# A change to a kernel

A Trainium2 kernel in raw Bass. Each change is traced through the code before it is run; then its result is given, and at the end why.

## The inputs

From the reference program:

~~~python
kernel_name = 'mk_perceiver_d1_seqx_r4_2d76fa'
~~~

The reference program's inputs, by name, type and shape:

~~~text
x: float32 [64, 32, 256]
ctx_1024: float32 [64, 257, 256]
L0_xattn_w_q: float32 [256, 1024]
L0_xattn_w_k: float32 [256, 1024]
L0_xattn_w_v: float32 [256, 1024]
L0_xattn_w_o: float32 [1024, 256]
L0_attn_Wq: float32 [256, 256]
L0_attn_Wk: float32 [256, 256]
L0_attn_Wv: float32 [256, 256]
L0_attn_Wo: float32 [256, 256]
L0_attn_bo: float32 [256]
L0_ffn_w_gate: float32 [704, 256]
L0_ffn_w_up: float32 [704, 256]
L0_ffn_w_down: float32 [256, 704]
~~~

## The kernel

This version passes the check below. Parts that the changes do not touch are left out, as marked.

~~~python
from contextlib import ExitStack
import concourse.bass as bass
from concourse import mybir
P = 128
ALU = mybir.AluOpType
ACT = mybir.ActivationFunctionType
F32 = mybir.dt.float32
U32 = mybir.dt.uint32
BF16 = mybir.dt.bfloat16
AX_X = mybir.AxisListType.X
LN_EPS = 1e-5
MASK_ADD = -10000.0
# ... lines 13 to 20 left out
class Chain:
    def __init__(self, eng, sem, per_tile):
        self.eng, self.sem, self.per_tile = eng, sem, per_tile
    def begin(self, tile):
        self.base, self.n = tile * self.per_tile, 0
    def __call__(self, ins):
        self.n += 1
        assert self.n <= self.per_tile
        ins.then_inc(self.sem, 1)
        self.eng.wait_ge(self.sem, self.base + self.n)
    def later(self, ins):
        self.n += 1
        ins.then_inc(self.sem, 1)
    def sync(self):
        self.eng.wait_ge(self.sem, self.base + self.n)
    def end(self):
        assert self.n == self.per_tile, (self.n, self.per_tile)
def perceiver_layer(nc, x, ctx_1024, xw_q, xw_k, xw_v, xw_o, sw_q, sw_k, sw_v, sw_o, sb_o,
                    w_gate, w_up, w_down, out):
    B, SQ, D = x.shape
    SK = ctx_1024.shape[1]
    XI = xw_q.shape[1]
    F = w_gate.shape[0]
    H = 16
    XD, SD = XI // H, D // H
    N = B * SQ
    T = N // P
    BT = P // SQ
    KD = D // P
    XP = XI // P
    FC = -(-F // P)
    FR = F - (FC - 1) * P
    NB, FB = D // QBLK, F // QBLK
# ... lines 54 to 56 left out
    HT = P // SD
    with ExitStack() as ctx:
        def sb(name, shape, dt=F32):
            return ctx.enter_context(nc.sbuf_tensor(name, shape, dt))
# ... lines 61 to 70 stand in the diff
        ident = sb("ident", [P, P])
        xwq = sb("xwq", [P, KD, XI])
        xwk = sb("xwk", [P, KD, XI])
        xwv = sb("xwv", [P, KD, XI])
        xwo = sb("xwo", [P, XP, D])
        swq, swk, swv, swo = (sb(n, [P, KD, D]) for n in ("swq", "swk", "swv", "swo"))
        bo_rows = sb("bo_rows", [P, D])
        wgT = sb("wgT", [P, KD, F])
        wuT = sb("wuT", [P, KD, F])
        wdT = sb("wdT", [P, FC, D])
        neg_half = sb("neg_half", [P, T])
        key_mask = sb("key_mask", [P, SK])
# ... lines 83 to 88 stand in the diff
        NS = T - 1 - W0
        WB = -(-NBLK // NS)
        WS = WB * QBLK
        w_raw = sb("w_raw", [P, NS * WS])
        w_cur, w_pow, w_xn = sb("w_cur", [P, WS]), sb("w_pow", [P, WS]), sb("w_xn", [P, WS])
        w_amax, w_scale, w_inv = sb("w_amax", [P, WB]), sb("w_scale", [P, WB]), sb("w_inv", [P, WB])
        s_dw, s_wq = sem("weight_steps"), sem("weight_slice_quantised")
        needs_all_keys = sb("needs_all_keys", [P, 1], mybir.dt.int32)
        n_stats, n_mv, n_ve, n_rstd = sb("n_stats", [P, T, 6]), sb("n_mv", [P, T, 2]), sb("n_ve", [P, T]), \
            sb("n_rstd", [P, T])
        n_shift = sb("n_shift", [P, T])
        a_v = sb("a_v", [P, H, SD + 1])
        f_hqT = sb("f_hqT", [P, FC, P])
        s_load, s_known = sem("later_weights_loaded"), sem("needs_all_keys_known")
        s_clear = sem("pads_cleared")
# ... lines 104 to 111 left out
        for at, dst in ((w_gate_at, wgT), (w_up_at, wuT)):
# ... lines 113 to 124 left out
        def statistics(part, step):
# ... lines 126 to 129 left out
            nc.vector.tensor_scalar(n_ve[:, t0:t1], n_mv[:, t0:t1, 1], LN_EPS, None, ALU.add).then_inc(s_n_ve, 1)
# ... lines 131 to 151 left out
        def cross_attention():
            with ExitStack() as st1:
                def psb(name, shape, dt=F32):
                    return st1.enter_context(nc.sbuf_tensor("x_" + name, shape, dt))
# ... lines 156 to 191 left out
                s_s, s_sh, s_e, s_p = sem("scores"), sem("shifted"), sem("exp_ready"), sem("probsT_ready")
# ... lines 193 to 199 left out
                s_fin = sem("bound_steps")
# ... lines 201 to 203 left out
                def sp_program(sp):
# ... lines 205 to 210 left out
                    def load_weight(dst, w, done):
                        sp.dma_start(dst[:], w.rearrange("(c p) n -> p c n", p=P)).then_inc(done, 16)
# ... lines 213 to 224 left out
                    for at, w in ((w_gate_at, w_gate), (w_up_at, w_up)):
                        dst = w_raw[:, at:at + FC * D].rearrange("p (c d) -> p c d", c=FC)
                        sp.dma_start(dst[:, 0:FC - 1, :],
                                     w[0:(FC - 1) * P, :].rearrange("(c p) d -> p c d", p=P)).then_inc(s_w, 16)
                        sp.dma_start(dst[0:FR, FC - 1, :], w[(FC - 1) * P:F, :]).then_inc(s_w, 16)
                    sp.dma_start(w_raw[:, w_down_at:w_down_at + KD * F].rearrange("p (c f) -> p c f", c=KD),
                                 w_down.rearrange("(c p) f -> p c f", p=P)).then_inc(s_w, 16)
                    for dst, w in ((swq, sw_q), (swk, sw_k), (swv, sw_v), (swo, sw_o)):
                        sp.dma_start(dst[:], w.rearrange("(c p) n -> p c n", p=P)).then_inc(s_load, 16)
# ... lines 234 to 238 left out
                def pool_program(pool):
                    def masks():
# ... lines 241 to 243 left out
                        for g in range(HG):
                            rows = slice(g * SQ, (g + 1) * SQ)
# ... lines 246 to 250 left out
                        pool.sem_inc(s_const_ready, 1)
                    def blanks():
# ... lines 253 to 260 left out
                        nc.gpsimd.memset(wdT[:, FC - 1, :], 0.0).then_inc(s_clear, 1)
                        nc.gpsimd.memset(a_v[:], 1.0).then_inc(s_clear, 1)
                        nc.gpsimd.memset(f_hqT[:], 0.0).then_inc(s_clear, 1)
                        nc.gpsimd.memset(key_copies[:], 0.0)
                        step(nc.gpsimd.memset(causal_rows[:], 0.0))
                        step(nc.gpsimd.affine_select(out=causal_rows[0:SQ], in_=causal_rows[0:SQ],
                                                     compare_op=ALU.is_ge, fill=NEG_HUGE, base=0,
                                                     pattern=[[0, BT], [1, SQ]], channel_multiplier=-1))
                        step(nc.gpsimd.affine_select(out=key_copies[:], in_=key_copies[:],
                                                     compare_op=ALU.not_equal, fill=1.0, base=0,
                                                     pattern=[[0, H], [1, SQ]], channel_multiplier=-1))
                        step(nc.gpsimd.affine_select(out=head_rows[:], in_=head_rows[:], compare_op=ALU.is_ge,
# ... lines 273 to 278 stand in the diff
                    nc.gpsimd.affine_select(out=ident[:], in_=ident[:], compare_op=ALU.not_equal, fill=1.0,
                                            base=0, pattern=[[-1, P]], channel_multiplier=1)
                    step(nc.gpsimd.memset(neg_half[:], -0.5))
                    for part, (t0, t1) in enumerate(PARTS):
# ... lines 283 to 291 left out
                def pe_program(pe):
# ... lines 293 to 318 left out
                    def scores(t):
                        pe.wait_ge(s_qc, t + 1)
                        pe.wait_ge(s_kc, t + 1)
                        pe.wait_ge(s_kca, t + 1)
                        for j in range(XP):
                            for b in range(BT):
                                last = nc.tensor.matmul(bank[0][b * SQ:(b + 1) * SQ, j * 2 * SQ:(j + 1) * 2 * SQ],
                                                        qT[:, j, b * SQ:(b + 1) * SQ],
                                                        kb[:, j, b].rearrange("p h k -> p (h k)"),
                                                        start=True, stop=True, tile_position=(0, b * SQ))
                        last.then_inc(s_s, 1)
                    def project_v(t, last_o):
                        if last_o is not None:
                            pe.wait_ge(s_oc, last_o)
                        for half in range(2):
                            for k in range(KD):
                                last = nc.tensor.matmul(bank45[:, half, :], xcT[:, KD + k, :],
                                                        xwv[:, k, half * 512:(half + 1) * 512],
                                                        start=(k == 0), stop=(k == KD - 1))
                        last.then_inc(s_v, 1)
                    def weigh(t, spread):
# ... lines 340 to 344 left out
                        for h in range(H):
                            j, half = h // 2, (h % 2) * XD
                            for b in range(BT):
                                rows = slice(b * SQ, (b + 1) * SQ)
# ... lines 349 to 352 left out
                    def output(t):
                        pe.wait_ge(s_oc, t + 1)
                        for j in range(XP):
                            last = nc.tensor.matmul(bank67[:, 0, 0:D], oT[:, j].rearrange("p b q -> p (b q)"),
                                                    xwo[:, j, :], start=(j == 0), stop=(j == XP - 1))
                        last.then_inc(s_y, 1)
# ... lines 359 to 409 left out
                def act_program(act):
                    def turned(src):
                        return src.rearrange("p (k n) -> p k n", n=P)
                    def copy_xc(t):
                        act.wait_ge(s_t, t + 1)
                        nc.scalar.copy(xcT[:], turned(bank[1][:])).then_inc(s_tc, 1)
                    def copy_q(t):
                        act.wait_ge(s_q, t + 1)
                        act.wait_ge(s_qu, t + 1)
                        nc.scalar.copy(qT[:].rearrange("p (a j) n -> p a (j n)", a=2), bank67[:]).then_inc(s_qc, 1)
# ... lines 420 to 422 left out
                    def copy_v(t):
                        act.wait_ge(s_v, t + 1)
                        nc.scalar.copy(v[:].rearrange("p (a n) -> p a n", a=2), bank45[:]).then_inc(s_vc, 1)
# ... lines 426 to 433 left out
                    def spread_k(t):
                        act.wait_ge(s_k, t + 1)
                        for i in range(2):
                            rows = slice(i * XD, (i + 1) * XD)
# ... lines 438 to 440 left out
                    act.wait_ge(s_c[0], 16 * BT)
# ... lines 442 to 446 left out
                    act.wait_ge(s_c[1], 16 * BT)
# ... lines 448 to 459 left out
                    act.wait_ge(s_c[2], 16 * BT)
# ... lines 461 to 474 left out
                    act.wait_ge(s_clear, 3)
                    for n, (parts, rows, width, dst) in enumerate(groups):
                        act.wait_ge(s_wt, n + 1)
                        nc.scalar.copy(dst, wt_bank[n % len(wt_bank)][0:rows, 0:width]).then_inc(s_wtc, 1)
                def dve_program(dve):
                    def tile_of(buf, t):
                        return buf[:, bass.ds(t, 1), :].rearrange("p o d -> p (o d)")
                    def normalise(t):
                        nc.vector.tensor_scalar(xn[:], tile_of(xall, t), mv[:, bass.ds(t, 1), 0:1].rearrange(
                            "p o e -> p (o e)"), rstd[:, bass.ds(t, 1)], ALU.subtract, ALU.mult).then_inc(s_xn, 1)
                    def spread_k(t):
                        dve.wait_ge(s_k, t + 1)
                        for i in range(2):
                            rows = slice(i * XD, (i + 1) * XD)
# ... lines 489 to 491 left out
                    def softmax_shift(t):
# ... lines 493 to 498 left out
                        nc.vector.tensor_tensor(pr[:], pr[:], pm[:].unsqueeze(2).to_broadcast([P, H, SQ]),
                                                ALU.subtract).then_inc(s_sh, 1)
# ... lines 501 to 522 left out
                    def add_residual(t):
                        dve.wait_ge(s_y, t + 1)
                        nc.vector.tensor_tensor(tile_of(xall, t), bank67[:, 0, 0:D], tile_of(xall, t),
                                                ALU.add).then_inc(s_x1, 1)
# ... lines 527 to 530 left out
                    def row_statistics(part):
# ... lines 532 to 540 left out
                        dve.sem_inc(s_ve, 1)
# ... lines 542 to 565 left out
                    dve.sem_inc(s_x1, 1)
                    dve.sem_inc(s_qu, 1)
# ... lines 568 to 582 left out
                    nc.vector.tensor_copy(reach[:], bank[1][:, 0:XP]).then_inc(s_colc, 1)
# ... lines 584 to 597 left out
                    step.begin(T - 1)
                    softmax_shift(T - 1)
                    softmax_divide(T - 1)
                    turn_probs()
# ... lines 602 to 611 stand in the diff
                    n_step.begin(0)
                    dve.wait_ge(s_n_st, T - 1)
                    statistics(0, n_step)
                    add_residual(T - 1)
                    dve.wait_ge(s_hb, 1)
                    fin(nc.vector.tensor_reduce(tops[0:XP, 1:2], bank[0][0:XP, 0:2], AX_X, ALU.max))
                    dve.sem_inc(s_tops, 1)
# ... lines 619 to 629 left out
                    dve.sem_inc(s_known, 1)
# ... lines 631 to 634 left out
        def all_keys():
            with ExitStack() as st1:
                def psb(name, shape, dt=F32):
                    return st1.enter_context(nc.sbuf_tensor("g_" + name, shape, dt))
# ... lines 639 to 658 left out
                sc = psb("scores", [P, 2, SK])
# ... lines 660 to 693 left out
                def sp_program(sp):
                    with failed(sp):
                        sp.dma_start(xall[:], x_dram).then_inc(s_xl, 16)
                        sp.sem_inc(s_yd, 16)
# ... lines 698 to 715 left out
                def pe_program(pe):
                    with failed(pe):
# ... lines 718 to 726 left out
                        pe.sem_inc(s_ct, 1)
                        with pe.Fori(0, B) as b:
# ... lines 729 to 761 left out
                            def scores(g):
                                for r in range(HG):
                                    h = g * HG + r
                                    last = nc.tensor.matmul(bank[1 + g % 2][r * SQ:(r + 1) * SQ, 0:SK], qz[:, h, :],
                                                            kT[:, h // 2, :], start=True, stop=True,
                                                            tile_position=(0, r * SQ))
                                last.then_inc(s_s, 1)
# ... lines 769 to 795 left out
                def act_program(act):
                    with failed(act):
# ... lines 798 to 802 left out
                        act.sem_inc(s_kvc, 1)
                        act.sem_inc(s_yc, 1)
                        with act.Fori(0, B) as b:
                            act.wait_ge(s_ct, b + 2)
                            nc.scalar.copy(ctxT[:], keys[:, :, 0:SK]).then_inc(s_cc, 1)
                            for n in range(NKV):
                                act.wait_ge(s_kv, b * NKV + n + 1)
                                if n < XP:
                                    nc.scalar.copy(kT[:, n, :], bank45[:, n % 2, 0:SK]).then_inc(s_kvc, 1)
                                else:
                                    c, half = divmod(n - XP, 2)
                                    m = crows(c)
                                    nc.scalar.copy(v[0:m, c, half * VH:(half + 1) * VH],
                                                   bank45[0:m, n % 2, 0:VH]).then_inc(s_kvc, 1)
# ... lines 817 to 831 left out
                            nc.scalar.copy(y[:], bank67[0:SQ, 1, 0:D]).then_inc(s_yc, 1)
                        act.wait_ge(s_n_shift, 3)
                def dve_program(dve):
                    with failed(dve):
# ... lines 836 to 844 left out
                        nc.vector.tensor_scalar(ve[:], mv[:, :, 1], LN_EPS, None, ALU.add).then_inc(s_ve, 1)
                        dve.wait_ge(s_rstd, 1)
                        for t in range(T):
                            if t >= 2:
                                dve.wait_ge(s_xt, t - 1)
                            nc.vector.tensor_scalar(xn[:, t % 2, :], xall[:, t, :], mv[:, t, 0:1], rstd[:, t:t + 1],
                                                    ALU.subtract, ALU.mult).then_inc(s_xn, 1)
# ... lines 852 to 855 left out
                        with dve.Fori(0, B) as b:
                            step.begin(b)
                            dve.wait_ge(s_q, b + 1)
                            for half in range(2):
                                rows = slice(half * XD, (half + 1) * XD)
                                nc.vector.tensor_copy(
                                    qz[rows, :, :].rearrange("p (j o) q -> p o j q", o=2)[:, half],
                                    bank[0][rows, 0:XP * SQ].rearrange("p (j q) -> p j q", j=XP)).then_inc(s_qc, 1)
                            for g in range(G):
# ... lines 865 to 874 left out
                                dve.sem_inc(s_p, 1)
                            step.end()
                        dve.wait_ge(s_yl, 16)
                        nc.vector.tensor_tensor(xall[:].rearrange("p t d -> p (t d)"),
                                                xall[:].rearrange("p t d -> p (t d)"),
                                                xnT[:].rearrange("p k n -> p (k n)"), ALU.add).then_inc(s_x1, 1)
# ... lines 881 to 885 left out
                        n_step = Chain(dve, s_n, 1)
# ... lines 887 to 890 left out
        def rest():
            with ExitStack() as st2:
                def psb(name, shape, dt=F32):
                    return st2.enter_context(nc.sbuf_tensor(name, shape, dt))
# ... lines 895 to 901 stand in the diff
                a_inv = psb("a_inv", [P, H])
                a_o = psb("a_o", [P, D])
                a_oT = psb("a_oT", [P, KD, P])
                a_res = psb("a_res", [P, D])
                f_stats, f_mv, f_ve, f_rstd = psb("f_stats", [P, 6]), psb("f_mv", [P, 2]), psb("f_ve", [P, 1]), \
                    psb("f_rstd", [P, 1])
                f_xn = psb("f_xn", [P, D])
                f_grid_x = psb("f_grid_x", [P, D])
                f_amax_x, f_scale_x, f_inv_x = psb("f_amax_x", [P, NB]), psb("f_scale_x", [P, NB]), psb("f_inv_x", [P, NB])
                f_grid = psb("f_grid", [P, F])
                f_amax, f_scale, f_inv = psb("f_amax", [P, FB]), psb("f_scale", [P, FB]), psb("f_inv", [P, FB])
                f_xq = psb("f_xq", [P, D])
                f_xqT = psb("f_xqT", [P, KD, P])
                f_th = psb("f_tanh", [P, F])
# ... lines 916 to 919 left out
                s_a = sem("a_dve_steps")
# ... lines 921 to 923 left out
                s_a_qk, s_a_qc, s_a_kb = sem("a_qk_projected"), sem("a_qT_ready"), sem("a_kblocks_ready")
                s_a_v, s_a_vc = sem("a_v_projected"), sem("a_v_ready")
                s_a_s, s_a_sh, s_a_e = sem("a_scores"), sem("a_shifted"), sem("a_exp_ready")
                s_a_st, s_a_begun = sem("a_exp_turned"), sem("a_values_begun")
                s_a_o, s_a_oc = sem("a_out"), sem("a_out_ready")
# ... lines 929 to 935 left out
                s_f_xq, s_f_xt, s_f_xc = sem("f_xq_ready"), sem("f_xq_turned"), sem("f_xqT_ready")
                s_f_g, s_f_u, s_f_th, s_f_h = sem("f_gate"), sem("f_up"), sem("f_tanh_ready"), sem("f_hidden_ready")
                s_f_hq, s_f_ht, s_f_hc = sem("f_hq_ready"), sem("f_hq_turned"), sem("f_hqT_ready")
                s_f_d, s_f_out, s_stored = sem("f_down"), sem("f_out_ready"), sem("out_stored")
                A_STEPS, X_STEPS, F_STEPS = 2, 1 + 2 + 1 + 3 + 2, 2 + 3 + 2
                def steps(eng, step):
                    for t in range(-1, 3):
                        step(t, True, t >= 0, t >= 1, t >= 2, False)
                    with eng.Fori(3, T - 1) as t:
# ... lines 945 to 952 stand in the diff
                        sp.wait_ge(s_f_out, t + 2)
                        sp.dma_start(out_dram[:, bass.ds(t, 1), :].rearrange("p o d -> p (o d)"),
                                     f_out[:]).then_inc(s_stored, 16)
                    sp.wait_ge(s_stored, 16 * T + 16)
                def pool_program(pool):
                    def root(ve, rstd, ready, done, t):
                        pool.wait_ge(ready, t + 1)
                        nc.gpsimd.tensor_tensor(rstd[:], ve[:], neg_half[:, 0:1], ALU.pow).then_inc(done, 1)
                    def rescale_x(t):
                        pool.wait_ge(s_f_xr, t + 1)
                        if not (isinstance(t, int) and t == 0):
                            pool.wait_ge(s_f_xt, t)
                        nc.gpsimd.tensor_tensor(f_xq[:].rearrange("p (n e) -> p n e", e=QBLK),
                                                f_xn[:].rearrange("p (n e) -> p n e", e=QBLK),
                                                f_scale_x[:].unsqueeze(2).to_broadcast([P, NB, QBLK]),
                                                ALU.mult).then_inc(s_f_xq, 1)
                    def residual(t):
                        pool.wait_ge(s_x2, t + 1)
                        nc.gpsimd.tensor_tensor(a_res[:], xall[:, bass.ds(t, 1), :].rearrange("p o d -> p (o d)"),
                                                bo_rows[:], ALU.add).then_inc(s_a_res, 1)
                    def step(t, project, attend, norm, gate, down):
                        if norm:
                            root(f_ve, f_rstd, s_f_ve, s_f_rstd, t - 1)
                        if attend:
                            residual(t)
                        if norm:
                            rescale_x(t - 1)
# ... lines 980 to 996 stand in the diff
                            pe.wait_ge(s_a_sh, shifted)
                        if turned is not None:
                            pe.wait_ge(s_n_xc, turned)
                        pe.wait_ge(s_f_hq, t + 1)
                        for c in range(FC):
                            m = P if c < FC - 1 else FR
                            last = nc.tensor.transpose(h_bank[c // 4][0:m, (c % 4) * P:(c % 4 + 1) * P],
                                                       f_hq[:, c * P:c * P + m], ident[:])
                        last.then_inc(s_f_ht, 1)
                    def turn_xn(t):
                        pe.wait_ge(s_n_xn, t + 1)
                        for k in range(KD):
                            last = nc.tensor.transpose(bank[0][:, k * P:(k + 1) * P], n_xn[:, k * P:(k + 1) * P],
                                                       ident[:])
                        last.then_inc(s_n_xt, 1)
                    def down_product(t, gated):
                        pe.wait_ge(s_f_hc, t + 1)
                        pe.wait_ge(s_f_out, t + 1)
                        if gated is not None:
                            pe.wait_ge(s_f_h, gated)
                        for c in range(FC):
# ... lines 1018 to 1040 stand in the diff
                                                            w[:, k, c0:c1], start=(k == 0), stop=(k == KD - 1))
                            last.then_inc(done, 1)
                    def values(t):
                        pe.wait_ge(s_x2, t + 1)
# ... lines 1045 to 1069 stand in the diff
                        pe.wait_ge(s_a_oc, t + 1)
                        for k in range(KD):
# ... lines 1072 to 1094 stand in the diff
                            project_qk(t + 1)
                        if attend:
                            values(t)
# ... lines 1098 to 1104 stand in the diff
                    steps(pe, step)
                def act_program(act):
                    def turned(src, n):
                        return src.rearrange("p (k n) -> p k n", n=P)[:, 0:n, :]
                    def copy_h(t):
                        act.wait_ge(s_f_ht, t + 1)
                        nc.scalar.copy(f_hqT[0:FR, FC - 1, :], h_bank[1][0:FR, (FC - 5) * P:(FC - 4) * P])
                        if FC > 5:
                            nc.scalar.copy(f_hqT[:, 4:FC - 1, :], turned(h_bank[1], FC - 5))
                        nc.scalar.copy(f_hqT[:, 0:4, :], turned(h_bank[0][:, :], 4)).then_inc(s_f_hc, 1)
                    def normalise_n(t):
# ... lines 1116 to 1120 left out
                        nc.scalar.activation(n_xn[:], xall[:, bass.ds(t, 1), :].rearrange("p o d -> p (o d)"),
                                             ACT.Identity, bias=n_shift[:, bass.ds(t, 1)],
                                             scale=n_rstd[:, bass.ds(t, 1)]).then_inc(s_n_xn, 1)
                    def copy_xn(t):
                        act.wait_ge(s_n_xt, t + 1)
                        nc.scalar.copy(n_xnT[:], turned(bank[0][:, :], KD)).then_inc(s_n_xc, 1)
                    def exp(t):
                        act.wait_ge(s_a_sh, t + 1)
# ... lines 1129 to 1153 stand in the diff
                        nc.scalar.copy(a_oT[:], turned(bank[0][:, :], KD)).then_inc(s_a_otc, 1)
                    def step(t, project, attend, norm, gate, down):
                        if project:
                            normalise_n(t + 1)
                        if gate:
                            copy_xq(t - 2)
                        if gate and not attend:
# ... lines 1161 to 1163 left out
                        if attend:
# ... lines 1165 to 1180 left out
                def dve_program(dve):
                    dve.sem_inc(s_x2, 1)
                    dve.sem_inc(s_f_out, 1)
                    a_step = Chain(dve, s_a, A_STEPS)
                    x_step = Chain(dve, s_fx, X_STEPS)
                    f_step = Chain(dve, s_f, F_STEPS)
# ... lines 1187 to 1190 left out
                    def add_out(t):
                        dve.wait_ge(s_f_d, t + 1)
                        dve.wait_ge(s_stored, 16 * t + 16)
                        nc.vector.tensor_tensor(f_out[:], down_bank, tile_of(t), ALU.add).then_inc(s_f_out, 1)
                    def step(t, project, attend, norm, gate, down):
# ... lines 1196 to 1203 stand in the diff
                            dve.wait_ge(s_a_res, t)
# ... lines 1205 to 1212 stand in the diff
                            x_step(nc.vector.bn_stats(f_stats[:], tile_of(t - 1)))
                            dve.sem_inc(s_f_st, 1)
                            x_step(nc.vector.bn_aggr(f_mv[:], f_stats[:]))
                            nc.vector.tensor_scalar(f_ve[:], f_mv[:, 1:2], LN_EPS, None, ALU.add).then_inc(s_f_ve, 1)
                        if attend:
                            dve.wait_ge(s_a_e, t + 1)
                            nc.vector.transpose(a_sT[:], a_s[:]).then_inc(s_a_st, 1)
                        if norm:
                            if gate:
                                dve.wait_ge(s_f_xq, t - 1)
                            dve.wait_ge(s_f_rstd, t)
                            x_step(nc.vector.tensor_scalar(f_xn[:], tile_of(t - 1), f_mv[:, 0:1], f_rstd[:],
                                                           ALU.subtract, ALU.mult))
                            xv = blocks(f_xn[:])
                            block_scales(nc, x_step, xv, f_amax_x[:], f_scale_x[:], f_inv_x[:])
                            in_units(nc, xv, f_inv_x[:], NB, xv, s_f_xs)
                        if gate:
                            f_step.begin(t - 2)
# ... lines 1231 to 1237 stand in the diff
                        if gate:
                            f_step.sync()
                            dve.wait_ge(s_f_u, t - 1)
                            f_step.later(nc.vector.scalar_tensor_tensor(
                                out=f_h[:], in0=f_h[:], scalar=0.5,
                                in1=bank67[:].rearrange("p a n -> p (a n)")[:, 0:F], op0=ALU.mult, op1=ALU.mult))
                        if norm:
                            from_grid(nc, x_step, f_xn[:], f_grid_x[:])
                        if gate:
                            f_step.sync()
                            dve.sem_inc(s_f_h, 1)
                            f_step.later(nc.vector.tensor_reduce(f_amax[:], blocks(f_h[:]), AX_X, ALU.max,
                                                                 apply_absolute_value=True))
                        if norm:
                            x_step.sync()
                            dve.sem_inc(s_f_xr, 1)
# ... lines 1254 to 1259 left out
                        if attend:
# ... lines 1261 to 1263 left out
                            nc.vector.tensor_tensor(a_o[:].rearrange("p (h d) -> p h d", h=H), heads[:, :, 0:SD],
                                                    a_inv[:].unsqueeze(2).to_broadcast([P, H, SD]),
                                                    ALU.mult).then_inc(s_a_oc, 1)
# ... lines 1267 to 1304 left out
    step(nc.vector.tensor_reduce(amax, w, AX_X, ALU.max, apply_absolute_value=True))
# ... lines 1306 to 1318 left out
    step.later(nc.vector.scalar_tensor_tensor(out=xn, in0=xn, scalar=BELOW_ONE, in1=p2, op0=ALU.mult, op1=ALU.add))
# ... lines 1320 to 1322 left out
def in_units(nc, w, inv, nb, out, done):
    nc.vector.scalar_tensor_tensor(out=out, in0=w, scalar=BELOW_ONE,
                                   in1=inv.unsqueeze(2).to_broadcast([P, nb, QBLK]),
                                   op0=ALU.mult, op1=ALU.mult).then_inc(done, 1)
def to_grid(nc, step, xn, square):
    step.later(nc.vector.scalar_tensor_tensor(out=xn, in0=square, scalar=GRID_BASE, in1=xn,
                                              op0=ALU.add, op1=ALU.subtract))
def from_grid(nc, step, xn, square):
    step.sync()
    step.later(nc.vector.scalar_tensor_tensor(out=xn, in0=square, scalar=GRID_BASE, in1=xn,
                                              op0=ALU.add, op1=ALU.subtract))
def rescale(nc, step, xn, scale, nb, out, done):
    step.sync()
    nc.vector.tensor_tensor(out, xn, scale.unsqueeze(2).to_broadcast([P, nb, QBLK]), ALU.mult).then_inc(done, 1)
# ... lines 1337 to 1363 left out
~~~

## The check

Each version is built for the chip and then run in the instruction-level simulator with its race detector on. The run must end, and the outputs must be finite and agree with the reference within bounds. A version can fail by a data race, a semaphore race, a deadlock, NaN or inf, wrong values, a read of memory that it has not written, or a refusal by the build. The simulator fills memory that was never written with NaN and refuses most reads of bytes that still belong to an earlier tile. The race detector takes semaphore waits and drains, with what follows from them, as order. Queue order serves between TensorE's matmuls and transposes, except in the row-tile case below; on another engine it does not order a compute instruction's write after an earlier compute instruction's read, whatever the distance. It also counts as data races, when nothing orders them, two engines on one PSUM bank and 32-partition quadrant, reads included; two matmuls from different row tiles of one tiling mode into one bank and quadrant; and two Pool instructions in which different Q7 cores both read or both write the same 16 partitions, the cores being counted from each operand's start partition. A wait on an engine's compute instruction covers its earlier compute instructions. Most reads of SBUF or PSUM bytes last written under another tensor's name are refused, padding included.

## Change 1, to the kernel above

~~~diff
--- before.py
+++ after.py
@@ -61,10 +61,10 @@
         def sem(name):
             return ctx.enter_context(nc.semaphore(name))
         bank = [ctx.enter_context(nc.psum_tensor(f"bank{i}", [P, 512], F32)) for i in range(2)]
-        bank2345 = ctx.enter_context(nc.psum_tensor("bank2345", [P, 4, 512], F32))
-        bank += [bank2345[:, 0, :], bank2345[:, 1, :]]
-        bank45 = bank2345[:, 2:4, :]
-        bank67 = ctx.enter_context(nc.psum_tensor("bank67", [P, 2, 512], F32))
+        bank234567 = ctx.enter_context(nc.psum_tensor("bank234567", [P, 6, 512], F32))
+        bank += [bank234567[:, 0, :], bank234567[:, 1, :]]
+        bank2345 = bank234567[:, 0:4, :]
+        bank45, bank67 = bank234567[:, 2:4, :], bank234567[:, 4:6, :]
         x_dram = x.rearrange("b s d -> (b s) d").rearrange("(t p) d -> p t d", p=P)
         out_dram = out.rearrange("b s d -> (b s) d").rearrange("(t p) d -> p t d", p=P)
         y_scratch = nc.dram_tensor("y_scratch", (N, D), F32, kind="Internal").ap()
@@ -83,6 +83,7 @@
         causal_rows = sb("causal_rows", [P, BT, SQ], BF16)
         key_copies = sb("key_copies", [P, H, SQ], BF16)
         head_rows = sb("head_rows", [P, HT])
+        odd_rows = sb("odd_rows", [P, 2])
         xall = sb("xall", [P, T, D])
         NBLK = 2 * FC * NB + KD * FB
         W0 = 2
@@ -273,6 +274,7 @@
                                                      fill=0.0, base=0, pattern=[[-SD, HT]], channel_multiplier=1))
                         step(nc.gpsimd.affine_select(out=head_rows[:], in_=head_rows[:], compare_op=ALU.is_ge,
                                                      fill=0.0, base=SD - 1, pattern=[[SD, HT]], channel_multiplier=-1))
+                        pool.sem_inc(s_clear, 1)
                     step = Chain(pool, s_const, 8 + HG + 2 + 2 - 1)
                     step.begin(0)
                     step(nc.gpsimd.memset(ident[:], 0.0))
@@ -602,10 +604,13 @@
                     add_residual(T - 2)
                     watch_queries(T - 1)
                     step.end()
-                    fin = Chain(dve, s_fin, 5)
+                    fin = Chain(dve, s_fin, 6)
                     fin.begin(0)
                     fin(nc.vector.tensor_tensor(reach[:], reach[:], q_top[:], ALU.mult))
                     dve.sem_inc(s_reach, 1)
+                    dve.wait_ge(s_clear, 4)
+                    fin(nc.vector.tensor_reduce(odd_rows[:], head_rows[:].rearrange("p (a i) -> p i a", i=2), AX_X,
+                                                ALU.add))
                     watch_context(T - 1)
                     take_stats(T - 2)
                     n_step = Chain(dve, s_n, 2)
@@ -895,7 +900,7 @@
                 n_xn = psb("n_xn", [P, D])
                 n_xnT = psb("n_xnT", [P, KD, P])
                 a_qT = psb("a_qT", [P, KD, P])
-                a_kb = psb("a_kblocks", [P, KD, BT, HT, SQ])
+                a_kb = psb("a_kblocks", [P, KD, BT, 2, SQ])
                 a_s = psb("a_s", [P, H, SQ])
                 a_sT = psb("a_sT", [P, H, SQ])
                 a_m = psb("a_m", [P, H])
@@ -945,8 +950,14 @@
                         step(t, True, True, True, True, True)
                     for t in range(T - 1, T + 3):
                         step(t, False, t < T, t <= T, t <= T + 1, True)
-                h_bank = (bank[2], bank[0][:, 2 * P:])
-                down_bank = bank45[:, 1, 2 * P:2 * P + D]
+                RG = P // 32
+                HW = KD * 2 * SQ
+                gate_bank, up_bank = bank234567[:, 0:2, :], bank67
+                h_bank = (bank45[:, 0, :], bank[0][:, 2 * P:])
+                qk_bank = bank45[:, 1, :]
+                xq_bank = down_bank = gate_bank[:, 1, 2 * P:2 * P + D]
+                v_bank = bank[1][:, 0:D]
+                score_heads = [8 * j + 2 * r + i for r in range(RG) for j in range(KD) for i in range(2)]
                 def sp_program(sp):
                     sp.sem_inc(s_stored, 16)
                     with sp.Fori(0, T) as t:
@@ -980,17 +991,24 @@
                     pool.wait_ge(s_load, 16 * 5)
                     steps(pool, step)
                 def pe_program(pe):
-                    def scores(t):
-                        nc.tensor.matmul(bank[2][:], causal_rows[:].rearrange("p b q -> p (b q)"),
-                                         key_copies[:].rearrange("p h k -> p (h k)"), start=True, stop=False)
+                    def scores(t, consumed):
+                        if consumed is not None:
+                            pe.wait_ge(s_f_h, consumed)
                         pe.wait_ge(s_a_kb, t + 1)
                         pe.wait_ge(s_a_qc, t + 1)
+                        for r in range(RG):
+                            nc.tensor.matmul(bank234567[:, 2 + r, 0:HW], causal_rows[:].rearrange("p b q -> p (b q)"),
+                                             key_copies[:, 0:HW // SQ].rearrange("p h k -> p (h k)"),
+                                             start=True, stop=False)
                         for j in range(KD):
-                            for b in range(BT):
-                                last = nc.tensor.matmul(bank[2][b * SQ:(b + 1) * SQ, j * HT * SQ:(j + 1) * HT * SQ],
-                                                        a_qT[:, j, b * SQ:(b + 1) * SQ],
-                                                        a_kb[:, j, b].rearrange("p h k -> p (h k)"),
-                                                        start=False, stop=(j == KD - 1), tile_position=(0, b * SQ))
+                            for r in range(RG):
+                                rows = slice(r * 32, (r + 1) * 32)
+                                for b in range(BT):
+                                    last = nc.tensor.matmul(
+                                        bank234567[b * SQ:(b + 1) * SQ, 2 + r, j * 2 * SQ:(j + 1) * 2 * SQ],
+                                        a_qT[rows, j, b * SQ:(b + 1) * SQ],
+                                        a_kb[rows, j, b].rearrange("p h k -> p (h k)"),
+                                        start=False, stop=(j == KD - 1), tile_position=(r * 32, b * SQ))
                         last.then_inc(s_a_s, 1)
                     def turn_h(t, shifted, turned):
                         if shifted is not None:
@@ -1018,23 +1036,25 @@
                             last = nc.tensor.matmul(down_bank, f_hqT[:, c, :], wdT[:, c, :],
                                                     start=(c == 0), stop=(c == FC - 1))
                         last.then_inc(s_f_d, 1)
-                    def turn_xq(t, projected):
-                        if projected:
-                            pe.wait_ge(s_a_vc, t + 3)
-                        else:
+                    def turn_xq(t, added):
+                        if not (isinstance(t, int) and t == 0):
                             pe.wait_ge(s_f_h, t)
+                        if added is not None:
+                            pe.wait_ge(s_f_out, added)
                         pe.wait_ge(s_f_xq, t + 1)
                         for k in range(KD):
-                            last = nc.tensor.transpose(bank67[:, 1, k * P:(k + 1) * P], f_xq[:, k * P:(k + 1) * P],
+                            last = nc.tensor.transpose(xq_bank[:, k * P:(k + 1) * P], f_xq[:, k * P:(k + 1) * P],
                                                        ident[:])
                         last.then_inc(s_f_xt, 1)
-                    def gate_up(t, added):
+                    def gate_up(t, added, shifted):
                         pe.wait_ge(s_f_xc, t + 1)
                         if not (isinstance(t, int) and t == 0):
                             pe.wait_ge(s_f_h, t)
                         if added is not None:
                             pe.wait_ge(s_f_out, added)
-                        for w, dst, done in ((wgT, bank45, s_f_g), (wuT, bank67, s_f_u)):
+                        for w, dst, done in ((wgT, gate_bank, s_f_g), (wuT, up_bank, s_f_u)):
+                            if w is wuT and shifted is not None:
+                                pe.wait_ge(s_a_sh, shifted)
                             for k in range(KD):
                                 for c0, c1 in ((0, 512), (512, F)):
                                     last = nc.tensor.matmul(dst[:, c0 // 512, 0:c1 - c0], f_xqT[:, k, :],
@@ -1045,25 +1065,25 @@
                         pe.wait_ge(s_a_vc, t + 1)
                         pe.wait_ge(s_a_st, t + 1)
                         pe.sem_inc(s_a_begun, 1)
-                        for h in range(H):
+                        for n, h in enumerate(score_heads):
                             for b in range(BT):
                                 rows = slice(b * SQ, (b + 1) * SQ)
                                 last = nc.tensor.matmul(bank[1][rows, h * (SD + 1):(h + 1) * (SD + 1)],
-                                                        a_sT[rows, h, :], a_v[rows, h, :], start=True, stop=True,
+                                                        a_sT[rows, n, :], a_v[rows, h, :], start=True, stop=True,
                                                         tile_position=(b * SQ, b * SQ))
                         last.then_inc(s_a_o, 1)
                     def project_qk(t):
                         pe.wait_ge(s_n_xc, t + 1)
                         for c, (w, j) in enumerate(((swq, 0), (swq, 1), (swk, 0), (swk, 1))):
                             for k in range(KD):
-                                last = nc.tensor.matmul(bank[3][:, c * P:(c + 1) * P], w[:, k, j * P:(j + 1) * P],
+                                last = nc.tensor.matmul(qk_bank[:, c * P:(c + 1) * P], w[:, k, j * P:(j + 1) * P],
                                                         n_xnT[:, k, :], start=(k == 0), stop=(k == KD - 1))
                         last.then_inc(s_a_qk, 1)
-                    def project_v(t, hidden):
-                        if hidden is not None:
-                            pe.wait_ge(s_f_h, hidden)
+                    def project_v(t, weighed):
+                        if weighed is not None:
+                            pe.wait_ge(s_a_oc, weighed)
                         for k in range(KD):
-                            last = nc.tensor.matmul(bank67[:, 1, D:2 * D], n_xnT[:, k, :], swv[:, k, :],
+                            last = nc.tensor.matmul(v_bank, n_xnT[:, k, :], swv[:, k, :],
                                                     start=(k == 0), stop=(k == KD - 1))
                         last.then_inc(s_a_v, 1)
                     def turn_o(t):
@@ -1072,23 +1092,25 @@
                             last = nc.tensor.transpose(bank[0][:, k * P:(k + 1) * P], a_o[:, k * P:(k + 1) * P],
                                                        ident[:])
                         last.then_inc(s_a_ot, 1)
-                    def output(t):
+                    def output(t, copied):
                         pe.wait_ge(s_a_otc, t + 1)
+                        if copied is not None:
+                            pe.wait_ge(s_a_vc, copied)
                         for k in range(KD):
                             last = nc.tensor.matmul(bank[1][:, 0:D], a_oT[:, k, :], swo[:, k, :],
                                                     start=(k == 0), stop=(k == KD - 1))
                         last.then_inc(s_a_y, 1)
                     def step(t, project, attend, norm, gate, down):
                         if attend:
-                            scores(t)
+                            scores(t, t - 2 if down else None)
                         if gate:
-                            turn_xq(t - 2, attend)
+                            turn_xq(t - 2, t - 2 if down else None)
                         if norm:
-                            output(t - 1)
+                            output(t - 1, t + 1 if attend else None)
                         if project:
                             turn_xn(t + 1)
                         if gate:
-                            gate_up(t - 2, t - 2 if down else None)
+                            gate_up(t - 2, t - 2 if down else None, t + 1 if attend else None)
                         if down:
                             turn_h(t - 3, t + 1 if attend else None, t + 2 if project else None)
                         if project:
@@ -1098,7 +1120,7 @@
                         if down:
                             down_product(t - 3, t - 1 if gate else None)
                         if project:
-                            project_v(t + 1, t - 1 if gate else None)
+                            project_v(t + 1, t + 1 if attend else None)
                         if attend:
                             turn_o(t)
                     pe.wait_ge(s_load, 16 * 5)
@@ -1129,25 +1151,25 @@
                         nc.scalar.activation(a_s[:], a_s[:], ACT.Exp).then_inc(s_a_e, 1)
                     def copy_xq(t):
                         act.wait_ge(s_f_xt, t + 1)
-                        nc.scalar.copy(f_xqT[:], turned(bank67[:, 1, :], KD)).then_inc(s_f_xc, 1)
+                        nc.scalar.copy(f_xqT[:], turned(xq_bank, KD)).then_inc(s_f_xc, 1)
                     def tanh(t):
                         act.wait_ge(s_f_g, t + 1)
-                        nc.scalar.activation(f_th[:], bank45[:].rearrange("p a n -> p (a n)")[:, 0:F], ACT.Tanh,
+                        nc.scalar.activation(f_th[:], gate_bank[:].rearrange("p a n -> p (a n)")[:, 0:F], ACT.Tanh,
                                              scale=0.5).then_inc(s_f_th, 1)
                     def grid(scaled, out, ready, done, t):
                         act.wait_ge(ready, t + 1)
                         nc.scalar.activation(out, scaled, ACT.Square, scale=GRID_SLOPE).then_inc(done, 1)
                     def copy_qk(t):
                         act.wait_ge(s_a_qk, t + 1)
-                        nc.scalar.mul(a_qT[:], turned(bank[3][:, :], KD), D ** -0.5).then_inc(s_a_qc, 1)
-                        for h in range(HT):
+                        nc.scalar.mul(a_qT[:], turned(qk_bank, KD), D ** -0.5).then_inc(s_a_qc, 1)
+                        for i in range(2):
                             last = nc.scalar.activation(
-                                a_kb[:, :, :, h, :], bank[3][:, KD * P:].rearrange("p (j b k) -> p j b k", j=KD, b=BT),
-                                ACT.Copy, scale=head_rows[:, h:h + 1])
+                                a_kb[:, :, :, i, :], qk_bank[:, KD * P:].rearrange("p (j b k) -> p j b k", j=KD, b=BT),
+                                ACT.Copy, scale=odd_rows[:, i:i + 1])
                         last.then_inc(s_a_kb, 1)
                     def copy_v(t):
                         act.wait_ge(s_a_v, t + 1)
-                        nc.scalar.copy(a_v[:, :, 0:SD], bank67[:, 1, D:2 * D].rearrange("p (h d) -> p h d", h=H))\
+                        nc.scalar.copy(a_v[:, :, 0:SD], v_bank.rearrange("p (h d) -> p h d", h=H))\
                             .then_inc(s_a_vc, 1)
                     def copy_oT(t):
                         act.wait_ge(s_a_ot, t + 1)
@@ -1196,8 +1218,9 @@
                         if attend:
                             a_step.begin(t)
                             dve.wait_ge(s_a_s, t + 1)
-                            a_scores = bank[2][:].rearrange("p (h k) -> p h k", h=H)
-                            a_step.later(nc.vector.tensor_reduce(a_m[:], a_scores, AX_X, ALU.max))
+                            a_scores = bank234567[:, 2:2 + RG, 0:HW].rearrange("p r (n k) -> p r n k", k=SQ)
+                            a_step.later(nc.vector.tensor_reduce(a_m[:].rearrange("p (r n) -> p r n", r=RG), a_scores,
+                                                                 AX_X, ALU.max))
                         if norm:
                             x_step.begin(t - 1)
                             dve.wait_ge(s_a_y, t)
@@ -1205,8 +1228,10 @@
                             x_step.later(nc.vector.tensor_tensor(tile_of(t - 1), bank[1][:, 0:D], a_res[:], ALU.add))
                         if attend:
                             a_step.sync()
-                            nc.vector.tensor_tensor(a_s[:], a_scores, a_m[:].unsqueeze(2).to_broadcast([P, H, SQ]),
-                                                    ALU.subtract).then_inc(s_a_sh, 1)
+                            nc.vector.tensor_tensor(
+                                a_s[:].rearrange("p (r n) k -> p r n k", r=RG), a_scores,
+                                a_m[:].rearrange("p (r n) -> p r n", r=RG).unsqueeze(3).to_broadcast(
+                                    [P, RG, H // RG, SQ]), ALU.subtract).then_inc(s_a_sh, 1)
                         if norm:
                             x_step.sync()
                             dve.sem_inc(s_x2, 1)
@@ -1231,7 +1256,7 @@
                             dve.wait_ge(s_f_th, t - 1)
                             f_step.later(nc.vector.scalar_tensor_tensor(
                                 out=f_h[:], in0=f_th[:], scalar=1.0,
-                                in1=bank45[:].rearrange("p a n -> p (a n)")[:, 0:F], op0=ALU.add, op1=ALU.mult))
+                                in1=gate_bank[:].rearrange("p a n -> p (a n)")[:, 0:F], op0=ALU.add, op1=ALU.mult))
                         if norm:
                             dve.wait_ge(s_f_xg, t)
                             to_grid(nc, x_step, f_xn[:], f_grid_x[:])
~~~

### Trace

1. The hunks, in order:
- PSUM: `bank234567` replaces `bank2345` and `bank67`. Call its six banks i0..i5: `bank45` = i2,i3; `bank67` = i4,i5.
- `odd_rows` [P,2] is added.
- Pool: an extra `s_clear` increment.
- DVE: `fin` goes from 5 to 6 steps, with a reduce into `odd_rows`.
- `a_kb` shrinks to 2 heads per block.
- Bank map: gate i0,i1; up i4,i5; `h_bank[0]` i2; `qk_bank` i3; xq and down in i1 columns 256:512; V in `bank[1]`.
- PE: scores go to i2..i5 by row tile; waits change in `turn_xq`, `gate_up`, `project_v`, `output` and `scores`.
- ACT and DVE views follow, with `score_heads` in `values`.

2. Shapes. The `(swq,0),(swq,1)` list gives KD=2 and D=256, so H=16, SD=16, HT=8. The old row `KD*HT*SQ` fills 512 columns, so SQ=32, BT=4, RG=4, HW=128. PSUM is 2+6 = 8 banks, which fits. F lies between 513 and 768 because `h_bank[1]` holds 256 columns, so gate uses at most columns 0:256 of i1 and does not overlap xq/down columns.

3. Do the heads match? Row tile r, block j holds channels 128j+32r..+32, which are heads 8j+2r and 8j+2r+1. `odd_rows[:, i]` sums `head_rows[:, 2a+i]` over a, which selects 16-row half i of each 32 rows. Columns of bank r are j, then i. Position n = 4r+2j+i, and `score_heads` runs r, j, i: n=0 is head 0, n=5 is r=1,j=0,i=1, head 3, and n=15 is head 15. `values` uses `a_sT[rows, n]` with `a_v[rows, h]`. Values agree.

4. Are the operands legal? The matmul has K=32 at partition 32r, M=32 at 32b, N=64, and `tile_position=(r*32, b*SQ)` matches both starts. Different row tiles write different banks, 2+r. The mask matmul is of another tiling mode and precedes them with `start=True`; the rest accumulate on bits it set in columns 0:128. DVE reads four banks with free dims 4,4,32, one PSUM input, fp32. The Trainium skill's advanced-details page allows one instruction over several banks.

5. `odd_rows`: `step(...)` waits on the last `head_rows` select, then `pool.sem_inc(s_clear, 1)` makes 4. The three memsets precede it on Pool, and those waits cover them, so ACT's `wait_ge(s_clear, 3)` cannot be met by the fourth in place of one of them. DVE waits for 4, and `fin` counts 6. Written before `rest()` reads it.

6. i1. `turn_xq(t-2)` waits `s_f_h >= t-2` (gate t-3 consumed) and `s_f_out >= t-2`; starting from 1, add_out(t-4) gives t-2. `gate_up` waits `s_f_xc`, so the ACT read is over. `down_product(t-3)` waits `s_f_h >= t-1`, the gate of this same step. At t=3 these are 1, 1 and 2. i1 is ordered.

7. i4,i5. Up products wait `s_a_sh >= t+1` when attending. `scores(t)` waits `s_f_h >= t-2`, which covers gate_up(t-3). At t=3 that is 1, from gate_up(0) in step 2. For t=2 no earlier up product exists. Ordered.

8. i2. `turn_h(t-3)` waits `s_a_sh >= t+1`; ACT's copy finishes at `s_f_hc`, which `down_product` awaits before the next `scores`. Ordered.

9. `bank[1]`. `output(t-1)` waits `s_a_vc >= t+1` for copy_v(t); `values(t)` waits `s_x2 >= t+1` for the DVE add; `project_v(t+1)` waits `s_a_oc >= t+1` for the head read. At t=0 only values(0) and project_v(1) run, with `s_a_vc >= 1`, then `s_a_oc >= 1`. Does the last wait close a cycle? DVE reaches `s_a_oc` after s_f_u and s_f_th, whose PE producers precede `project_v`, and `down_product` precedes it also. No cycle appears.

10. i3. `scores(t)` writes r=1 here; DVE reads it in `a_scores` for the max and for the subtraction that raises `s_a_sh`. Later in the same PE step `project_qk(t+1)` writes `qk_bank`, the same i3, all quadrants. Which wait separates DVE's reads from that write? `project_qk` itself has only `pe.wait_ge(s_n_xc, t + 1)`. For t>=2 with attend, `gate_up(t-2, ..., t+1)` has already waited `s_a_sh >= t+1`. The reverse direction is closed: `scores(t+1)` now waits `s_a_kb` and `s_a_qc` before its mask.

11. The first trips have no gate: `step(t, True, t >= 0, t >= 1, t >= 2, False)`. At t=0 PE runs scores(0), turn_xn(1), project_qk(1), values(0). Neither `gate_up` nor `turn_h` runs, so no `s_a_sh` wait is met. turn_xn(1) waits `s_n_xn >= 2`, from normalise_n(1), first in ACT's step; project_qk(1) waits `s_n_xc >= 2`, from copy_xn(1). At t=1, output(0) waits `s_a_otc >= 1` and `s_a_vc >= 2`, both from step 0; then project_qk(2) again lacks an `s_a_sh >= 2` wait. Formerly `bank[3]` belonged to QK alone, so none was needed.

12. Could `s_n_xc` carry it indirectly? Only if ACT did exp(t), which waits `s_a_sh`, before copy_xn(t+1). Those ACT step lines, and part of `normalise_n`, are left out. The printed parts show `normalise_n`, `copy_xq`, a gate branch, three hidden lines including its body, then `if attend:`. No printed wait orders the pair. The `n_xn` path itself has no need of the scores.

13. Consequence if unordered: at t=0, PE writes i3 while DVE reads i3 in the same quadrants. The PSUM page of the Trainium skill treats this as a collision, and the check counts it even without overlapping bytes. The columns do overlap, 0:128.

14. Weighing: head order, the new bank waits of i1, i2, i4, i5 and `bank[1]`, and the pad semaphore all close. The one open place is i3 in steps 0 and 1, where the protecting wait sits only inside `gate_up` and `turn_h`. The forecast is a PSUM race between `project_qk(1)` and DVE's read of scores(0), with remaining doubt from the hidden ACT order.

Verdict before the run: it fails with a data race (chance of passing: 30 in 100).

### Result

The version failed with a data race.

~~~text
PsumBankConflict: PSUM bank conflict (core 0): PE WRITE(bank234567) and the earlier DVE READ(bank234567) both use PSUM bank 5, partitions 0-31, and nothing orders them: the earlier instruction is DVE instruction #454 and engine PE is only synchronized with DVE instructions through #452.
Prior Instruction I-3057 : DVE TensorTensor wait:S[a_dve_steps]>=1 out=[dt.float32@a_s_set:[[512, 128], [1, 512]]] in=[dt.float32@bank234567_set+1024:[[3072, 128], [512, 4], [1, 128]], dt.float32@a_m_set:[[16, 128], [1, 16], [0, 32]]] op=AluOpType.subtract  update:S[a_shifted]++1
Current Instruction I-1215 :  PE Matmult wait:S[n_xnT_ready]>=2 out=[dt.float32@bank234567_set+1536:[[3072, 128], [1, 128]]] in=[dt.float32@n_xnT_set:[[256, 128], [1, 128]], dt.float32@swq_set:[[512, 128], [1, 128]]] start_tensor_calc=True stop_tensor_calc=False tile_size=(128, 128) tile_position=(0, 0) 
~~~

## Trying a fix

Steps 10, 11 and 13 found this fault. PSUM bank 5 is i3: PE I-1215, after `n_xnT_ready` >= 2, is `project_qk(1)`; DVE #454 is the subtraction updating `a_shifted`. PE knows DVE through #452 only. A wait inside `project_qk` must cover steps 0 and 1.

~~~diff
--- before.py
+++ after.py
@@ -1075,4 +1075,6 @@
                     def project_qk(t):
                         pe.wait_ge(s_n_xc, t + 1)
+                        if not (isinstance(t, int) and t == 0):
+                            pe.wait_ge(s_a_sh, t)
                         for c, (w, j) in enumerate(((swq, 0), (swq, 1), (swk, 0), (swk, 1))):
                             for k in range(KD):
~~~

`project_qk(t + 1)` now waits `s_a_sh >= t + 1`, after both DVE reads of scores(t). The call for tile 0 has no earlier scores and skips it. The subtraction needs only scores(t) and output(t-1), both issued earlier by PE, so no cycle shows. The other shared banks appear closed. The main risk is a deadlock that this race hid: `project_v` now waits `s_a_oc`, while part of the ACT and DVE order is left out. Chance of passing: 80 in 100.

The patched version passed the check.

The run confirms that the wait closes the race and that the check finds no deadlock or second fault behind it; it was not run on a chip. The patch cures the fault, giving up overlap of `project_qk` with the max and subtraction in steps 0 and 1. "needs only scores(t) and output(t-1)" is false: `dve.wait_ge(s_a_res, t)` comes first too.

## Why change 1 failed

The message and the check give the rule: two engines on one PSUM bank and 32-partition quadrant need an order, reads included. Before the change scores sat in `bank[2]` and QK in `bank[3]`, so separate banks protected these lines without a wait.

A chip is exposed too: the Trainium skill's PSUM page says a PE write at the same time as a VectorE read there raises `PSUM_COLLISION`, mostly with wrong read data. Columns 0:128 are also overwritten.

The trace in hindsight. Steps 10 and 11 decided it and hold.

Step 12 rested on left-out ACT lines; the result settles that they give no order between the subtraction and `project_qk(1)` at t=0. The same gap at t=1, named in step 11, is likely but was not shown by a run of its own; the patched version closes it too, since its wait stands at every attending step that projects. The other banks, closed in steps 6 to 9, are borne out by the patched version, which adds only this wait and passes.

To carry over. When a change moves one product into a PSUM bank that another engine still reads for a different product, check that each access to that bank from a different engine is ordered with that read, by a wait of its own or through other waits, in the first loop trips too, where conditional stages carrying such a wait may not run.
